# A change to a kernel

A Trainium2 kernel in raw Bass. Each change is traced through the code before it is run; then its result is given, and at the end why.

## The inputs

From the reference program:

~~~python
kernel_name = 'mk_adaln_d2_jaxref_r8_c3ef0d'
~~~

The reference program's inputs, by name, type and shape:

~~~text
L0_attn_x: float32 [8, 512, 128]
L0_attn_Wqkv: float32 [128, 384]
L0_attn_bqkv: float32 [384]
L0_attn_Wout: float32 [128, 128]
L0_attn_bout: float32 [128]
L0_ffn_w_gate: float32 [352, 128]
L0_ffn_w_up: float32 [352, 128]
L0_ffn_w_down: float32 [128, 352]
L0_c: float32 [8, 128]
L0_wmod: float32 [128, 768]
L1_attn_w_qkv: float32 [384, 128]
L1_attn_b_qkv: float32 [384]
L1_attn_w1_write: float32 [64, 128]
L1_attn_w2_write: float32 [64, 128]
L1_attn_w1_read: float32 [64, 128]
L1_attn_w2_read: float32 [64, 128]
L1_attn_w_out: float32 [128, 128]
L1_attn_b_out: float32 [128]
L1_attn_decay_logits: float32 [16]
L1_attn_bias_scale: float32 [16]
L1_ffn_w1_w: float32 [512, 128]
L1_ffn_w1_s: float32 [512]
L1_ffn_w2_w: float32 [512, 128]
L1_ffn_w2_s: float32 [512]
L1_ffn_h1_w: float32 [512, 512]
L1_ffn_h1_s: float32 [512]
L1_ffn_h2_w: float32 [512, 512]
L1_ffn_h2_s: float32 [512]
L1_ffn_w3_w: float32 [128, 512]
L1_ffn_w3_s: float32 [128]
L1_c: float32 [8, 128]
L1_wmod: float32 [128, 768]
~~~

## The kernel

This version passes the check below. Parts that the changes do not touch are left out, as marked.

~~~python
from contextlib import ExitStack
import concourse.bass as bass
import numpy as np
from concourse import mybir
F32 = mybir.dt.float32
F16 = mybir.dt.float16
BF16 = mybir.dt.bfloat16
I32 = mybir.dt.int32
ACT = mybir.ActivationFunctionType
ALU = mybir.AluOpType
AX = mybir.AxisListType
P = 128
B, T, D = 8, 512, 128
NT = T // P
FF = 352
HID = 512
NO = HID // P
H, DH = 16, 8
NL = 6
# ... lines 20 to 24 left out
def tiles(ap, n=NT):
    return ap.rearrange("p (t c) -> p t c", t=n)
def over(ap, n):
    return ap.rearrange("p (o c) -> p o c", o=1).to_broadcast([ap.shape[0], n, ap.shape[1]])
def each(ap, n):
    return ap.rearrange("p (c o) -> p c o", o=1).to_broadcast([ap.shape[0], ap.shape[1], n])
# ... lines 31 to 33 left out
class Chip:
    def __init__(self, nc, ctx):
        self.nc, self.ctx = nc, ctx
        self.pe, self.dve, self.act, self.pool, self.sp = nc.tensor, nc.vector, nc.scalar, nc.gpsimd, nc.sync
# ... lines 38 to 40 left out
    def sb(self, name, cols, dt=F32, rows=P, at=None):
        return (at or self.ctx).enter_context(self.nc.sbuf_tensor(name, [rows, cols], dt))[:, :]
    def banks(self, i, n):
        return self.psum[:, i * 512:(i + n) * 512]
    def signals(self, stage, names, at=None):
        return [(at or self.ctx).enter_context(self.nc.semaphore(f"{stage}_{n}")) for n in names.split()]
# ... lines 47 to 57 left out
        sb = c.sb
        self.X = sb("X", B * T)
        self.ident, self.identh, self.maskh, self.neghalf = sb("ident", P), sb("identh", P, BF16), sb("maskh", P, BF16), sb("neghalf", P)
        self.chan = {n: sb(n, B) for n in ("ca0", "sa0", "ca1", "sa1", "cb1", "sb1")}
        self.rows = {2: sb("rows2", B * len(GROUPS[2]) * D)}
# ... lines 63 to 70 left out
def norm_dve(dve, sh, b, xh, sig, free=()):
# ... lines 72 to 104 left out
def prepare(c, t, sh):
    pe, dve, act, pool, sp, bank = c.pe, c.dve, c.act, c.pool, c.sp, c.bank
    own = ExitStack()
    with own:
# ... lines 109 to 112 left out
        sb = lambda *a, **k: c.sb(*a, at=own, **k)
# ... lines 114 to 126 left out
        parts, mid = (sb(n, len(order) * D, dt=BF16, rows=W3) for n in ("parts", "mid"))
        pick = sb("pick", B, dt=BF16, rows=W3)
        part = lambda n: full[:, order.index(n) * D:(order.index(n) + 1) * D]
# ... lines 130 to 240 left out
def attention0(c, t, sh):
    pe, dve, act, pool, sp, bank = c.pe, c.dve, c.act, c.pool, c.sp, c.bank
    own = ExitStack()
    with own:
        sb = lambda *a, **k: c.sb(*a, at=own, **k)
# ... lines 246 to 252 left out
        s_pv, s_out, s_rsum, s_proj, s_Y, s_add, s_bias = c.signals("1", "pv out rsum proj Y add bias", own)
# ... lines 254 to 259 left out
        psA, psS, psP, psO, psY = bank[0:2], bank[2:4], bank[4:6], bank[6], bank[7]
# ... lines 261 to 455 left out
def quantise_dve(dve, src, n, tmps, s_step, k, before=(), before_tmps=()):
    amax, scale, inv, u, w = (x[:, 0:m] for x, m in zip(tmps, (n, n, n, n * 16, n * 16)))
# ... lines 458 to 460 left out
    dve.tensor_reduce(amax, tiles(src, n), AX.X, ALU.max, apply_absolute_value=True).then_inc(s_step, 1)
# ... lines 462 to 488 left out
def quantise_pool(pool, dst, n, tmps, s_step, k, s_out, before=()):
    scale, u = tmps[1][:, 0:n], tmps[3][:, 0:n * 16]
# ... lines 491 to 494 left out
def ffn0(c, t, sh):
    pe, dve, act, pool, sp, bank = c.pe, c.dve, c.act, c.pool, c.sp, c.bank
    own = ExitStack()
    with own:
        sb = lambda *a, **k: c.sb(*a, at=own, **k)
        FP = 3 * P
        HALVES = 2 * B
        s_w, s_pad = c.signals("2", "w pad")
        s_wstep, s_wq, s_wturn, s_wT = c.signals("2", "wstep wq wturn wT")
# ... lines 504 to 521 left out
        half = lambda x: h_[x // 2 % 2][:, x % 2 * 2 * FF:(x % 2 + 1) * 2 * FF]
# ... lines 523 to 538 left out
        def rows_dve(b):
# ... lines 540 to 551 left out
            dve.tensor_scalar(sh.ve, tiles(sh.mv)[:, :, 1], EPS, None, ALU.add).then_inc(s_ve, 1)
# ... lines 553 to 562 left out
        def rows_pool(b):
# ... lines 564 to 575 left out
            pool.tensor_tensor(tiles(m), tiles(xh), over(sh.row("cb0", b), NT), ALU.mult).then_inc(s_hm, 1)
            pool.wait_ge(s_hm, 2 * b + 1)
            pool.tensor_tensor(tiles(m), tiles(m), over(sh.row("sb0", b), NT), ALU.add).then_inc(s_hm, 1)
# ... lines 579 to 597 left out
        def hidden_act(b):
# ... lines 599 to 602 left out
            act.activation(xqT, psT, ACT.Copy).then_inc(s_xqT, 1)
# ... lines 604 to 635 left out
        def on_pe():
            def weights_pe():
                for k, n in enumerate(names):
                    yield from blank(9)
                    pe.wait_ge(s_wq, k + 1)
# ... lines 641 to 676 left out
        def on_act():
            def weights_act():
                for k, n in enumerate(names):
                    yield from blank(10)
                    act.wait_ge(s_wturn, k + 1)
                    act.activation(wT[n], psH[k % 2][:, 0:FP], ACT.Copy).then_inc(s_wT, 1)
                    yield
            def keep_tile(x, i):
# ... lines 685 to 687 left out
                act.activation(hqT[i], psH[i][:, 0:FP], ACT.Copy).then_inc(s_kept, 1)
# ... lines 689 to 701 left out
        def on_dve():
            def residual(b):
# ... lines 704 to 706 left out
                dve.tensor_tensor(tiles(Y), tiles(psY), over(sh.row("gb0", b), NT), ALU.mult).then_inc(s_Y, 1)
# ... lines 708 to 725 left out
        def on_pool():
            first(rows_pool, hidden_pool, weights_pool)
            for x in range(HALVES + 1):
# ... lines 729 to 739 left out
                if x < HALVES:
# ... lines 741 to 747 left out
def attention1(c, t, sh):
    nc, pe, dve, act, pool, sp, bank = c.nc, c.pe, c.dve, c.act, c.pool, c.sp, c.bank
    own = ExitStack()
    with own:
        sb = lambda *a, **k: c.sb(*a, at=own, **k)
        SCALE = float(DH) ** -0.5
# ... lines 754 to 764 stand in the diff
        SEG = NT + NP
        MAX_UNIT = 2.0 ** 15
# ... lines 767 to 772 stand in the diff
        s_LT, s_raw, s_dec32, s_rawlo, s_d16, s_dlo = c.signals("3", "LT raw dec32 rawlo d16 dlo")
        s_wstd, s_wline = c.signals("3", "wstd wline")
        s_fetch = c.signals("3", "fetch0 fetch1 fetch2 fetch3")
        s_inc, s_wq, s_own, s_ra, s_off, s_rb, s_rc, s_mx = c.signals("3", "inc wq own ra off rb rc mx")
        s_split, s_mT, s_mrow = c.signals("3", "split mT mrow")
        s_mset = c.signals("3", "mset0 mset1")
# ... lines 779 to 806 stand in the diff
        mrow = [sb(f"mrow{i}", P, dt=F16, rows=3 * G * NT) for i in range(2)]
        mleft, ident16 = sb("mleft", G * NT), sb("ident16", P, dt=F16)
        oS, O, oT = (sb(n, T) for n in ("oS", "O", "3oT"))
        Y = oT
        rs = sb("rs", 4 * NT)
        lg, bs = sb("lg", H), sb("bs", H)
        lgc, bsc = sb("lgc", 1, rows=NR), sb("bsc", 1, rows=NR)
        psD, psX, psDT, psXT, psO, psA = bank[0], c.banks(1, 2), bank[3], c.banks(4, 2), bank[6], bank[7]
        psM = psXT[0:3 * G * NT, NP * P:(NP + 1) * P]
# ... lines 816 to 827 stand in the diff
            return next((b for b in range(B) if rows_slot(b) + after == n), None)
        def sides(make):
            begun = {b: make(b) for b in range(1, B)}
            def go(n):
                for b in begun:
                    if n >= H * (b - 1) - AHEAD:
                        step(begun[b])
            for n in range(-AHEAD, 0):
                go(n)
            return go
        def on_sp():
            for dst, src in ((wqkv, t["wqkv1"]), (bqk, t["bqk1"]), (wl, t["wl"])):
                sp.dma_start(dst, src).then_inc(s_w, 16)
            for dst, src in ((lg, t["lg"].partition_broadcast(P)), (lgc, t["lgc"]), (bs, t["bs"].partition_broadcast(P)), (bsc, t["bsc"]), (wo, t["wo1"])):
                sp.dma_start(dst, src).then_inc(s_wb, 16)
            def blocks(n, p, r0, r1):
                return scr[n][p][r0:r1].rearrange("r h t -> (r h) t")
            def keep_std(b):
                p = b % 2
                sp.wait_ge(s_std, 2 * b + 2)
                if b >= 2:
# ... lines 849 to 855 stand in the diff
                    sp.dma_start(blocks("a", p, 0, 2 * DH)[:, off[a]:off[a + 1]].rearrange("(k p) t -> p k t", k=2), s4[:, 2:4, 0:P * a]).then_inc(s_wstd, 16)
                    sp.dma_start(blocks("a", p, 2 * DH, 3 * DH)[:, off[a]:off[a + 1]], s4[:, 2, 0:P * a]).then_inc(s_wstd, 16)
            def keep_lines(b):
# ... lines 859 to 878 stand in the diff
                sp.dma_start(QO[g % RING][R_LINES:R_MAX, :], mrow[g % 2]).then_inc(s_mset[g % 2], 16)
            sp.wait_ge(s_zero, 1 + 4 * RING)
            for i in range(RING):
                sp.dma_start(KB[i][R_LINES:R_MAX, :], units).then_inc(s_ones, 16)
                for x in range(2):
# ... lines 884 to 890 stand in the diff
            fetch(1)
            keep_std(1)
            for g in range(GROUPS_):
# ... lines 894 to 902 stand in the diff
            yield from blank(3)
            pe.wait_ge(s_xh, b + 1)
# ... lines 905 to 945 left out
        def operands_dve(b):
# ... lines 947 to 957 left out
            dve.tensor_scalar(nmean, tiles(sh.mv)[:, :, 0], -1.0, None, ALU.mult)
            dve.tensor_scalar(sh.ve, tiles(sh.mv)[:, :, 1], EPS, None, ALU.add).then_inc(s_ve, 1)
            yield from blank(10)
            dve.wait_ge(s_sq, b + 1)
            dve.tensor_reduce(n2.rearrange("p (s h) -> p s h", s=8), sq.rearrange("p (s i h) -> p s h i", s=8, i=NL), AX.X, ALU.add).then_inc(s_n2, 1)
# ... lines 963 to 967 left out
            for j in range(2):
                ps, hi, lo = psA[0:NR, :], part(raw, 2 - 2 * j), part(raw, 3 - 2 * j)
                dve.wait_ge(s_raw, 2 * b + j + 1)
                if j == 0:
# ... lines 972 to 980 stand in the diff
        def operands_act(b):
            yield from blank(3)
# ... lines 983 to 985 left out
            for i in range(NT):
                a_ = act.activation(xh[:, i * D:(i + 1) * D], sh.x(b)[:, i * D:(i + 1) * D], ACT.Identity, bias=shift[:, i:i + 1], scale=sh.rstd[:, i:i + 1])
            a_.then_inc(s_xh, 1)
# ... lines 989 to 992 left out
            act.activation(hT[:, 1:T + 1], psA, ACT.Identity, bias=sh.chan["sa1"][:, b:b + 1], scale=sh.chan["ca1"][:, b:b + 1]).then_inc(s_hT, 1)
            yield
            for j in range(2):
                act.wait_ge(s_qkmm, 2 * b + j + 1)
                if j == 0 and b:
                    act.wait_ge(s_L, b)
# ... lines 999 to 1007 stand in the diff
                act.wait_ge(s_line, 2 * b + s + 1)
                if s == 0 and b:
                    act.wait_ge(s_mult, 2 * b)
                    act.wait_ge(s_dlo, 2 * b)
                act.activation(part(cp, s), psA, ACT.Copy).then_inc(s_cp, 1)
                yield
            yield from blank(6)
# ... lines 1015 to 1025 stand in the diff
            pool.wait_ge(s_ve, b + 1)
            if b:
                pool.wait_ge(s_xh, b)
# ... lines 1029 to 1032 left out
            for j in range(2):
# ... lines 1034 to 1036 left out
                pool.tensor_copy(part(std, 2 * j), x32[j]).then_inc(s_hi, 1)
                pool.wait_ge(s_hi, 2 * b + j + 1)
                pool.tensor_tensor(part(std, 2 * j + 1), x32[j], part(std, 2 * j), ALU.subtract).then_inc(s_std, 1)
                yield
            yield from blank(2)
            points = cp.rearrange("p (t f c h) -> p t f c h", t=NT, f=4, c=4)
            Mv = M.rearrange("p (s w i h) -> p s w i h", s=8, w=2, i=NL)
# ... lines 1044 to 1046 left out
            for j in range(2):
                p1, p2 = points[:, :, 2 * j], points[:, :, 2 * j + 1]
                for x, i0 in ((0, 0), (1, 3), (2, 5)):
                    n = 3 - x
                    one = lambda q: q[:, :, x:x + 1, :].to_broadcast([P, NT, n, H])
                    to = Mv[:, NT * j:NT * (j + 1), :, i0:i0 + n, :]
# ... lines 1053 to 1063 left out
            pool.tensor_tensor(Lv[:, r, 2], Mv[:, r, 1, 3], Mv[:, r, 0, 3], ALU.subtract)
            pool.tensor_tensor(Lv[:, r, 3], Mv[:, r, 1, 2], Mv[:, r, 0, 2], ALU.subtract).then_inc(s_L, 1)
            pool.wait_ge(s_L, b + 1)
            if b:
                pool.wait_ge(s_d16, 2 * b)
# ... lines 1069 to 1071 left out
            for i in range(3):
                for k, (x_, y_) in enumerate(((rn, rn), (nh, n2))):
# ... lines 1074 to 1078 left out
                pool.wait_ge(s_newton, 12 * b + 4 * i + 4)
                if i < 2:
                    yield
# ... lines 1082 to 1090 stand in the diff
                i, h = place(n)
                return x[i][:, h * T + a * P:h * T + (a + 1) * P]
            def decayed(n, k, a):
                i, h = place(n)
                at = h * KX + off[a] + k * P
                return KA[i][:, at:at + P]
            def incidences(n):
                if n % G == 0:
                    pe.wait_ge(s_fetch[n // G % RING], 64 * (n // H + 1))
# ... lines 1100 to 1113 stand in the diff
                for x, (k, a) in enumerate(BY_ROW):
                    m = pe.matmul(psX[:, x * P:(x + 1) * P], block(QO, n, a), decayed(n, k, a), start=True, stop=True, skip_group_check=True)
                m.then_inc(s_off, 1)
            def incidences_by_key(n):
# ... lines 1118 to 1131 stand in the diff
                if n:
                    pe.wait_ge(s_expo, n)
                for x, (k, a) in enumerate(PAIRS):
                    m = pe.matmul(psXT[:, x * P:(x + 1) * P], decayed(n, k, a), block(QO, n, a), start=True, stop=True, skip_group_check=True)
                m.then_inc(s_offT, 1)
            def turn_maxima(g):
                pe.wait_ge(s_split, 5 * (g + 1))
                if g:
                    pe.wait_ge(s_mrow, g)
                pe.matmul(psM, m16[g % 2], ident16, start=True, stop=True).then_inc(s_mT, 1)
            def values(q, k):
                b = q // 4
                if k == 0:
                    pe.wait_ge(s_expd, G * (q + 1))
                    pe.wait_ge(s_expo, G * (q + 1))
                    if q:
                        pe.wait_ge(s_O, q)
                at, first = k * P, NT + sum(NT - 1 - x for x in range(k))
                for c0, c1, e0 in ((at, at + P, at), (at + P, T, first * P)):
                    if c0 < c1:
# ... lines 1152 to 1158 stand in the diff
            def turn_out(q):
                pe.wait_ge(s_oS, q + 1)
                for i in range(NT):
                    m = pe.transpose(psO[:, i * P:(i + 1) * P], oS[:, i * P:(i + 1) * P], sh.ident)
# ... lines 1163 to 1177 left out
                    m = pe.matmul(psA[:, i * D:(i + 1) * D], oT[:, i * P:(i + 1) * P], wo, start=True, stop=True)
                m.then_inc(s_proj, 1)
# ... lines 1180 to 1217 stand in the diff
                if b is not None:
                    turn_rows(b)
                b = rows_at(n, 1)
# ... lines 1221 to 1235 stand in the diff
                dve.tensor_reduce(tiles(mo[g % 2][:, x * NT * NT:(x + 1) * NT * NT])[:, :, 0], tiles(psD), AX.X, ALU.max).then_inc(s_ra, 1)
            def largest_below(n):
                g, x = divmod(n, G)
                to = tiles(mo[g % 2][:, x * NT * NT:(x + 1) * NT * NT])
                dve.wait_ge(s_off, n + 1)
                dve.tensor_reduce(to[:, 2:4, 1:3], psX[:, 0:T].rearrange("p (a k c) -> p a k c", a=2, k=2), AX.X, ALU.max).then_inc(s_rb, 1)
                dve.tensor_reduce(mo[g % 2][:, x * NT * NT + 5:x * NT * NT + 16:10], tiles(psX[:, T:NP * P], 2), AX.X, ALU.max).then_inc(s_rc, 1)
                if x == G - 1:
                    dve.wait_ge(s_rc, n + 1)
                    if g >= 2:
                        dve.wait_ge(s_split, 5 * (g - 1))
                    dve.tensor_reduce(mx[g % 2], tiles(mo[g % 2], G * NT), AX.X, ALU.max).then_inc(s_mx, 1)
            def normalise(q):
                g4 = q % 4
                pv = psO.rearrange("p (i j e) -> p i j e", i=NT, j=4)
                rv = rs.rearrange("p (i j o) -> p i j o", i=NT, j=4)
                dve.wait_ge(s_oT, q + 1)
                dve.reciprocal(rv, pv[:, :, :, DH:DH + 1]).then_inc(s_rcp, 1)
                dve.wait_ge(s_rcp, q + 1)
                if g4 == 0 and q:
                    dve.wait_ge(s_OT, q // 4)
                dve.tensor_tensor(O.rearrange("p (i j e) -> p i j e", i=NT, j=H)[:, :, 4 * g4:4 * g4 + 4, :],
                                  pv[:, :, :, 0:DH], rv.to_broadcast([P, NT, 4, DH]), ALU.mult).then_inc(s_O, 1)
            def residual(b):
# ... lines 1260 to 1262 left out
                dve.tensor_tensor(tiles(Y), tiles(psA), over(sh.row("ga1", b), NT), ALU.mult).then_inc(s_Y, 1)
            dve.memset(units, MAX_UNIT).then_inc(s_zero, 1)
            for i in range(RING):
                for x in (QO, KB, KC, KA):
                    dve.memset(x[i].bitcast(I32), 0).then_inc(s_zero, 1)
            dve.wait_ge(s_sig, 1)
# ... lines 1269 to 1276 stand in the diff
            dve.tensor_scalar(bqk[:, 0:1], bqk[:, 0:1], SCALE, None, ALU.mult)
            dve.tensor_copy(ident16, sh.ident)
# ... lines 1279 to 1318 stand in the diff
                act.wait_ge(s_offT, n + 1)
                if n >= NE:
                    act.wait_ge(s_pv, (n - NE) // G + 1)
# ... lines 1322 to 1328 stand in the diff
                    act.wait_ge(s_mset[g % 2], 16 * (g // 2))
                act.activation(mrow[g % 2], psM, ACT.Copy).then_inc(s_mrow, 1)
            def gather(q):
                act.wait_ge(s_pv, q + 1)
                if q:
                    act.wait_ge(s_oT, q)
                act.activation(oS, psO, ACT.Copy).then_inc(s_oS, 1)
            def keep_rows(b):
# ... lines 1337 to 1339 left out
                act.activation(oT, psA, ACT.Copy).then_inc(s_rows, 1)
            act.wait_ge(s_wb, 80)
            act.activation(lg, lg, ACT.Sigmoid)
            act.activation(lgc, lgc, ACT.Sigmoid).then_inc(s_sig, 1)
            act.wait_ge(s_clamp, 1)
            act.activation(lg, lg, ACT.Ln)
            act.activation(lgc, lgc, ACT.Ln).then_inc(s_ln, 1)
            act.wait_ge(s_ln, 1)
# ... lines 1348 to 1373 stand in the diff
                done = 5 * g
                pool.wait_ge(s_mx, g + 1)
                if g >= 2:
                    pool.wait_ge(s_mT, g - 1)
                pool.tensor_scalar(mleft, mx[g % 2], -1.0 / MAX_UNIT, None, ALU.mult).then_inc(s_split, 1)
                pool.wait_ge(s_split, done + 1)
                pool.tensor_copy(parts[0], mleft).then_inc(s_split, 1)
                pool.wait_ge(s_split, done + 2)
                pool.tensor_tensor(mleft, mleft, parts[0], ALU.subtract).then_inc(s_split, 1)
                pool.wait_ge(s_split, done + 3)
                pool.tensor_copy(parts[1], mleft).then_inc(s_split, 1)
                pool.wait_ge(s_split, done + 4)
                pool.tensor_tensor(parts[2], mleft, parts[1], ALU.subtract).then_inc(s_split, 1)
            flag = dict(allow_small_or_imprecise_dtypes=True)
            pool.iota(Dq, pattern=[[1, P]], base=0, channel_multiplier=0, **flag)
            pool.iota(Dk, pattern=[[-1, KX // 2]], base=KX // 2, channel_multiplier=0, **flag)
            for x in past:
                g_ = pool.memset(x, 1.0)
            g_.then_inc(s_past, 1)
            pool.iota(D0[1], pattern=[[1, P]], base=0, channel_multiplier=-1, **flag)
# ... lines 1394 to 1410 stand in the diff
                    pool.wait_ge(s_bias, b + 1)
                    pool.tensor_tensor(sh.x(b), sh.x(b), Y, ALU.add).then_inc(s_add, 1)
# ... lines 1413 to 1418 left out
def ffn1(c, t, sh, out):
    pe, dve, act, pool, sp, bank = c.pe, c.dve, c.act, c.pool, c.sp, c.bank
    own = ExitStack()
    with own:
        sb = lambda *a, **k: c.sb(*a, at=own, **k)
        s_w, s_wa = c.signals("4", "w wa")
        s_whi, s_wlo, s_wmax, s_some, s_any, s_flag, s_seen = c.signals("4", "whi wlo wmax some any flag seen")
        norm = c.signals("4", "stats aggr ve rstd xh")
        s_stats, s_aggr, s_ve, s_rstd, s_xh = norm
        s_xT, s_h32, s_hhi, s_hlo = c.signals("4", "xT h32 hhi hlo")
        s_gate, s_up, s_sil, s_gated, s_hid, s_gelu, s_hi, s_lo = c.signals("4", "gate up sil gated hid gelu hi lo")
        s_proj, s_Y, s_add, s_store = c.signals("4", "proj Y add store")
        width = {"w1": HID, "w2": HID, "h1": NO * HID, "h2": NO * HID, "w3": NO * D}
# ... lines 1432 to 1439 left out
        Y = sb("4Y", T)
        psT, psY, ps = bank[0], bank[1], bank[2:8]
# ... lines 1442 to 1460 left out
        def on_sp():
            for n in ("w1", "w2"):
                sp.dma_start(w32[n], t[n]).then_inc(s_w, 16)
            for n in ("h1", "w3"):
                sp.dma_start(tiles(w32[n]), t[n].rearrange("(k p) o -> p k o", p=P)).then_inc(s_w, 16)
            for n in sc:
                sp.dma_start(sc[n], t[n]).then_inc(s_w, 16)
            for b in range(B):
                sp.wait_ge(s_add, b + 1)
                sp.dma_start(out[b:b + 1].rearrange("o (t p) c -> p (o t) c", p=P), tiles(sh.x(b))).then_inc(s_store, 16)
# ... lines 1471 to 1480 left out
        def normed_dve(b):
# ... lines 1482 to 1488 left out
            dve.tensor_tensor(hT[p][1], h32[p], hT[p][0], ALU.subtract).then_inc(s_hlo, 1)
            yield
        def normed_act(b):
# ... lines 1492 to 1496 left out
            act.activation(hT[p][0], h32[p], ACT.Copy).then_inc(s_hhi, 1)
# ... lines 1498 to 1502 left out
        def on_pe():
# ... lines 1504 to 1521 left out
            def rows(x, k, at=0, n=T):
                return [y[:, k * T + at:k * T + at + n] for y in x]
            for pair in range(B // 2):
                side = both(normed_pe, pair + 1)
                for s in range(2):
                    b = 2 * pair + s
                    for o in range(NO):
# ... lines 1529 to 1532 left out
                        passes(ps[bank_of(pair, k)], [(column(wt["w1"], 0, o), hT[s])]).then_inc(s_gate, 1)
                        emptied(pe, pair, k + 1)
                        passes(ps[bank_of(pair, k + 1)], [(column(wt["w2"], 0, o), hT[s])]).then_inc(s_up, 1)
                        step(side)
                for l, w in enumerate(("h1", "h2")):
                    for s in range(2):
                        for o in range(NO):
# ... lines 1540 to 1543 left out
                            passes(ps[bank_of(pair, k)], [(column(wt[w], j, o), rows(act_[s][l], j)) for j in range(NO)]).then_inc(s_hid, 1)
# ... lines 1545 to 1555 left out
        def on_act():
            act.dma_start(tiles(w32["h2"]), t["h2"].rearrange("(k p) o -> p k o", p=P)).then_inc(s_wa, 16)
# ... lines 1558 to 1560 left out
            for n, i in pieces:
                act.activation(wt[n][0][:, i:i + HID], w32[n][:, i:i + HID], ACT.Copy).then_inc(s_whi, 1)
                step(side, 2)
            step(side, 24)
            def split(pair, layer, s, o):
                f = split_of(pair, layer, s, o)
                act.wait_ge(s_gated, 8 * pair + 4 * s + o + 1) if layer == 0 else act.wait_ge(s_gelu, 16 * pair + 8 * (layer - 1) + 4 * s + o + 1)
                act.activation(act_[s][layer % 2][0][:, o * T:(o + 1) * T], f32_[f % 3], ACT.Copy).then_inc(s_hi, 1)
            for pair in range(B // 2):
                side = both(normed_act, pair + 1)
                for s in range(2):
                    for o in range(NO):
# ... lines 1573 to 1576 left out
                        act.activation(g_[(8 * pair + n) % 3], ps[bank_of(pair, 2 * n)], ACT.Silu, scale=sc["w1s"][:, o:o + 1]).then_inc(s_sil, 1)
# ... lines 1578 to 1581 left out
                for l, scale in enumerate(("h1s", "h2s")):
                    for s in range(2):
                        for o in range(NO):
# ... lines 1585 to 1587 left out
                            act.activation(f32_[f % 3], ps[bank_of(pair, 16 + n)], ACT.Gelu, scale=sc[scale][:, o:o + 1]).then_inc(s_gelu, 1)
# ... lines 1589 to 1591 left out
        def on_dve():
            side = both(normed_dve, 0)
            for j, (n, i) in enumerate(pieces):
                hi, lo, full = (x[:, i:i + HID] for x in (*wt[n], w32[n]))
                dve.wait_ge(s_whi, j + 1)
                dve.tensor_tensor(lo, full, hi, ALU.subtract).then_inc(s_wlo, 1)
# ... lines 1598 to 1606 left out
            dve.tensor_scalar(flag, any_, 0.0, None, ALU.is_gt).then_inc(s_flag, 1)
            def split(pair, layer, s, o):
# ... lines 1609 to 1611 left out
                dve.tensor_tensor(lo, f32_[f % 3], hi, ALU.subtract).then_inc(s_lo, 1)
            for pair in range(B // 2):
                side = both(normed_dve, pair + 1)
                for s in range(2):
                    for o in range(NO):
# ... lines 1617 to 1623 left out
                        dve.scalar_tensor_tensor(f32_[f % 3], ps[bank_of(pair, 2 * n + 1)], sc["w2s"][:, o:o + 1], g_[(8 * pair + n) % 3], ALU.mult, ALU.mult).then_inc(s_gated, 1)
# ... lines 1625 to 1631 left out
                for s in range(2):
# ... lines 1633 to 1636 left out
                    dve.tensor_tensor(tiles(Y), tiles(psY), over(sh.row("gb1", b), NT), ALU.mult).then_inc(s_Y, 1)
# ... lines 1638 to 1697 left out
~~~

## The check

Each version is built for the chip and then run in the instruction-level simulator with its race detector on. The run must end, and the outputs must be finite and agree with the reference within bounds. A version can fail by a data race, a semaphore race, a deadlock, NaN or inf, wrong values, a read of memory that it has not written, or a refusal by the build. The simulator fills memory that was never written with NaN and refuses most reads of bytes that still belong to an earlier tile. The race detector takes semaphore waits and drains, with what follows from them, as order. Queue order serves between TensorE's matmuls and transposes, except in the row-tile case below; on another engine it does not order a compute instruction's write after an earlier compute instruction's read, whatever the distance. It also counts as data races, when nothing orders them, two engines on one PSUM bank and 32-partition quadrant, reads included; two matmuls from different row tiles of one tiling mode into one bank and quadrant; and two Pool instructions in which different Q7 cores both read or both write the same 16 partitions, the cores being counted from each operand's start partition. A wait on an engine's compute instruction covers its earlier compute instructions. Most reads of SBUF or PSUM bytes last written under another tensor's name are refused, padding included.

## Change 1, to the kernel above

~~~diff
--- before.py
+++ after.py
@@ -754,11 +754,13 @@
         NR, KX = NL * H, T * (NT - 1) // 2
         VH = DH + 1
         NP4 = 4 * 4 * H
-        HEADS, G, RING, LAG = B * H, 4, 4, 8
+        HEADS, G, RING, LAG, NV = B * H, 4, 4, 8, 3
         GROUPS_ = HEADS // G
         LAST = HEADS + LAG + 4 * G
-        R_STD, R_DEC, R_LINES = 3 * DH, 3 * DH + 3 * NL, 3 * DH + 6 * NL
+        R_NEAR = 3 * NL
+        R_STD, R_DEC, R_LINES = R_NEAR + 3 * DH, R_NEAR + 3 * DH + 3 * NL, R_NEAR + 3 * DH + 6 * NL
         R_MAX = R_LINES + 3
+        HB = P // 2
         PAIRS = [(k, a) for k in range(NT) for a in range(k + 1, NT)]
         BY_ROW = [(0, 2), (1, 2), (0, 3), (1, 3), (0, 1), (2, 3)]
         NP = len(PAIRS)
@@ -767,6 +769,7 @@
         off = [P * a * (a - 1) // 2 for a in range(NT + 1)]
         s_w, s_wb, s_edge = c.signals("3", "w wb edge")
         s_iota, s_sig, s_clamp, s_ln, s_dk, s_dec, s_zero, s_ones, s_W, s_Wm, s_past = c.signals("3", "iota sig clamp ln dk dec zero ones W Wm past")
+        s_arg, s_half, s_mask = c.signals("3", "arg half mask")
         s_stats, s_aggr, s_ve, s_rstd, s_shift, s_xh = c.signals("3", "stats aggr ve rstd shift xh")
         s_xT, s_hT, s_qkmm, s_x32, s_hi, s_std = c.signals("3", "xT hT qkmm x32 hi std")
         s_vmm, s_vv, s_line, s_cp, s_mult, s_L, s_sq, s_n2, s_rn, s_newton, s_Ln = c.signals("3", "vmm vv line cp mult L sq n2 rn newton Ln")
@@ -779,28 +782,33 @@
         s_incT, s_wk, s_ownT, s_offT, s_expd, s_expo = c.signals("3", "incT wk ownT offT expd expo")
         s_pv, s_oS, s_oT, s_rcp, s_O, s_OT, s_rows, s_proj, s_Y, s_add, s_bias = c.signals("3", "pv oS oT rcp O OT rows proj Y add bias")
         scr = {n: nc.dram_tensor(f"scr_{n}", [2, r, H, w], F16, kind="Internal").ap()
-               for n, r, w in (("q", R_MAX, T), ("k", R_STD + 3 * NL, T), ("a", R_DEC, KX))}
+               for n, r, w in (("q", R_MAX, T), ("k", R_STD + 3 * NL, T), ("a", R_DEC - R_NEAR, KX))}
         hT, xh = sb("3hT", T + 1), sb("3xh", T)
         std = sb("std", 4 * T, dt=F16)
         raw = sb("raw", 4 * T, dt=F16, rows=NR)
         dq, dk = sb("dq", 2 * T, dt=F16, rows=NR), sb("dk", 2 * KX, dt=F16, rows=NR)
-        vv = [sb(f"vv{i}", NT * H * VH + 32) for i in range(3)]
+        dqn, dkn = sb("dqn", T, dt=F16, rows=NR), sb("dkn", T, dt=F16, rows=NR)
+        vv = [sb(f"vv{i}", NT * H * VH + 32) for i in range(NV)]
         M, L, sq, cp = sb("M", 8 * 2 * NR), sb("L", 8 * NR), sb("sq", 8 * NR), sb("cp", NT * NP4)
         x32 = [M[:, i * T:(i + 1) * T] for i in range(2)]
         dk32, dq32 = sq[0:NR, 0:KX], cp[0:NR, 0:T]
+        dqn32, dkn32 = cp[0:NR, T:T + NT * HB], cp[0:NR, T + NT * HB:T + 2 * NT * HB]
         n2, rn, nh = (sb(n, 8 * H) for n in ("n2", "rn", "nh"))
         wqkv, wl, wo, bqk = sb("3wqkv", 3 * D), sb("wl", NP4), sb("3wo", D), sb("3bqk", 2)
         nmean, shift = sb("3nmean", NT), sb("3shift", NT)
-        W, WT = sb("W", H * P), sb("WT", H * P)
+        W, WT = sb("W", H * HB), sb("WT", H * HB)
+        maskq, maskk = sb("maskq", P, dt=BF16), sb("maskk", HB, dt=BF16)
         Dq, Dk = sb("Dq", P, rows=NR), sb("Dk", KX // 2, rows=NR)
         QO = [sb(f"QO{i}", G * T, dt=F16) for i in range(RING)]
         KB = [sb(f"KB{i}", G * T, dt=F16) for i in range(RING)]
         KC = [sb(f"KC{i}", G * T, dt=F16) for i in range(RING)]
         KA = [sb(f"KA{i}", G * KX, dt=F16) for i in range(RING)]
-        ET = [sb(f"ET{i}", SEG * P) for i in range(7)]
+        ET = [sb(f"ET{i}", SEG * P) for i in range(8)]
         NE = len(ET)
         units = ET[0][0:3, 0:G * T // 2].bitcast(F16)
-        D0, past = ([ET[x][:, i * P:(i + 1) * P] for i in range(2)] for x in (1, 2))
+        D0, past = ([ET[x][:, T + i * P:T + (i + 1) * P] for i in range(2)] for x in (1, 2))
+        D0h, pasth = ([ET[x][:, T + 2 * P + i * HB:T + 2 * P + (i + 1) * HB] for i in range(2)] for x in (1, 2))
+        cut = ET[3][:, T:T + HB].bitcast(BF16)
         mo = [sb(f"mo{i}", G * NT * NT) for i in range(2)]
         mx = [sb(f"mx{i}", G * NT) for i in range(2)]
         m16 = [sb(f"m16{i}", 3 * G * NT, dt=F16) for i in range(2)]
@@ -816,12 +824,14 @@
         part = lambda x, i, w=T: x[:, i * w:(i + 1) * w]
         rows_of = lambda x, n: x.rearrange("p (k t) -> p k t", k=n)
         hnow = lambda i: hT[:, 1 + i * P:1 + (i + 1) * P]
+        half = lambda x, i: tiles(x)[:, :, i * HB:(i + 1) * HB]
+        HALVES = (slice(0, HB), slice(HB, P))
         def place(n):
             return n // G % RING, n % G
         def group_at(n, after):
             q, r = divmod(n - after - G - LAG, G)
             return q if r == 0 and 0 <= q < GROUPS_ else None
-        AHEAD = 10
+        AHEAD = 11
         def rows_slot(b):
             return H * b + 31
         def rows_at(n, after):
@@ -849,7 +859,7 @@
                     for i in range(RING):
                         sp.wait_ge(s_fetch[i], 64 * (b - 1))
                 s4 = rows_of(std, 4)
-                for n, k0, twice in (("q", 0, (DH, 0)), ("k", 2, (0, 2 * DH))):
+                for n, k0, twice in (("q", 0, (R_NEAR + DH, R_NEAR)), ("k", 2, (R_NEAR, R_NEAR + 2 * DH))):
                     sp.dma_start(blocks(n, p, twice[0], twice[0] + 2 * DH).rearrange("(k p) t -> p k t", k=2), s4[:, k0:k0 + 2, :]).then_inc(s_wstd, 16)
                     sp.dma_start(blocks(n, p, twice[1], twice[1] + DH), part(std, k0)).then_inc(s_wstd, 16)
                 for a in range(1, NT):
@@ -859,20 +869,23 @@
                 p = b % 2
                 sp.wait_ge(s_dlo, 2 * b + 2)
                 sp.wait_ge(s_rawlo, 2 * b + 2)
-                for n, r0, x, first_twice in (("a", R_STD, rows_of(dk, 2), False), ("k", R_STD, rows_of(raw, 4)[:, 2:4], False),
+                for n, r0, x, first_twice in (("a", 3 * DH, rows_of(dk, 2), False), ("k", R_STD, rows_of(raw, 4)[:, 2:4], False),
                                               ("q", R_STD, rows_of(dq, 2), True), ("q", R_DEC, rows_of(raw, 4)[:, 0:2], True)):
                     two, one = (r0 + NL, r0) if first_twice else (r0, r0 + 2 * NL)
                     sp.dma_start(blocks(n, p, two, two + 2 * NL).rearrange("(k p) t -> p k t", k=2), x).then_inc(s_wline, 16)
                     sp.dma_start(blocks(n, p, one, one + NL), x[:, 0, :]).then_inc(s_wline, 16)
+                for n, x, z, parts in (("k", dkn, 0, (0, 1, 0)), ("q", dqn, 1, (0, 0, 1))):
+                    for i, hilo in enumerate(parts):
+                        sp.dma_start(half(blocks(n, p, NL * i, NL * (i + 1)), z), tiles(part(x, hilo, T // 2))).then_inc(s_wline, 16)
             def fetch(g):
                 i, b = g % RING, g // RING
                 if g % RING == 0:
                     sp.wait_ge(s_wstd, 160 * (b + 1))
-                    sp.wait_ge(s_wline, 128 * (b + 1))
+                    sp.wait_ge(s_wline, 224 * (b + 1))
                 if g >= RING:
                     sp.wait_ge(s_ownT, G * (g - RING + 1))
                     sp.wait_ge(s_offT, G * (g - RING + 1))
-                for dst, r0, n, k0, k1 in ((QO, 0, "q", 0, R_MAX), (KC, R_DEC, "k", R_STD, R_DEC), (KB, 0, "k", 0, R_STD), (KA, 0, "a", 0, R_DEC)):
+                for dst, r0, n, k0, k1 in ((QO, 0, "q", 0, R_MAX), (KC, R_DEC, "k", R_STD, R_DEC), (KB, 0, "k", 0, R_STD), (KA, R_NEAR, "a", 0, R_DEC - R_NEAR)):
                     sp.dma_start(dst[i][r0:r0 + k1 - k0, :].rearrange("p (h t) -> p h t", h=G), scr[n][b % 2][k0:k1, G * i:G * (i + 1), :]).then_inc(s_fetch[i], 16)
             def set_maxima(g):
                 sp.wait_ge(s_mrow, g + 1)
@@ -884,7 +897,10 @@
                     sp.dma_start(KA[i][R_LINES:R_MAX, x * G * KX // 2:(x + 1) * G * KX // 2], units[:, 0:G * KX // 2]).then_inc(s_ones, 16)
                 for p in range(2):
                     sp.dma_start(scr["q"][p][R_LINES:R_MAX, G * i:G * (i + 1), :], KC[0][0:3, :].rearrange("p (h t) -> p h t", h=G)).then_inc(s_ones, 16)
-            sp.wait_ge(s_ones, 5 * RING * 16)
+            for n in ("q", "k"):
+                for p in range(2):
+                    sp.dma_start(scr[n][p][0:R_NEAR].rearrange("r (g h) t -> (r g) (h t)", g=H // G), KC[0][0:R_NEAR * H // G, :]).then_inc(s_ones, 16)
+            sp.wait_ge(s_ones, 5 * RING * 16 + 64)
             keep_std(0)
             keep_lines(0)
             fetch(0)
@@ -894,9 +910,9 @@
                 b, x = divmod(g, RING)
                 if x == 2 and b + 1 < B:
                     keep_lines(b + 1)
-                set_maxima(g)
                 if g + 2 < GROUPS_:
                     fetch(g + 2)
+                set_maxima(g)
                 if x == 2 and b + 2 < B:
                     keep_std(b + 2)
         def operands_pe(b):
@@ -972,9 +988,11 @@
                     if b:
                         dve.wait_ge(s_dlo, 2 * b)
                     for a in range(1, NT):
-                        v = dve.tensor_tensor(dk32[:, off[a]:off[a + 1]], ps[:, 0:P * a], Dk[:, KX // 2 - P * a:], ALU.mult)
+                        dve.tensor_tensor(dk32[:, off[a]:off[a + 1]], ps[:, 0:P * a], Dk[:, KX // 2 - P * a:], ALU.mult)
+                    v = dve.tensor_tensor(tiles(dkn32), half(ps, 0), over(Dk[:, KX // 2 - HB:], NT), ALU.mult)
                 else:
-                    v = dve.tensor_tensor(tiles(dq32), tiles(ps), over(Dq, NT), ALU.mult)
+                    dve.tensor_tensor(tiles(dq32), tiles(ps), over(Dq, NT), ALU.mult)
+                    v = dve.tensor_tensor(tiles(dqn32), half(ps, 1), over(Dq[:, 0:HB], NT), ALU.mult)
                 v.then_inc(s_dec32, 1)
                 dve.tensor_tensor(lo, ps, hi, ALU.subtract).then_inc(s_rawlo, 1)
                 yield from blank(2)
@@ -999,9 +1017,9 @@
                 act.activation(x32[j], psA, ACT.Identity, bias=bqk[:, j:j + 1], scale=SCALE if j == 0 else 1.0).then_inc(s_x32, 1)
                 yield
             act.wait_ge(s_vmm, b + 1)
-            if b >= 3:
-                act.wait_ge(s_pv, 4 * (b - 2))
-            act.activation(vv[b % 3][:, 0:NT * H * VH].rearrange("p (i h e) -> p i h e", i=NT, h=H)[:, :, :, 0:DH],
+            if b >= NV:
+                act.wait_ge(s_pv, 4 * (b - NV + 1))
+            act.activation(vv[b % NV][:, 0:NT * H * VH].rearrange("p (i h e) -> p i h e", i=NT, h=H)[:, :, :, 0:DH],
                            psA.rearrange("p (i h e) -> p i h e", i=NT, h=H), ACT.Copy).then_inc(s_vv, 1)
             yield
             for s in range(2):
@@ -1015,11 +1033,12 @@
             for j in range(2):
                 act.wait_ge(s_LT, 2 * b + j + 1)
                 if j == 0 and b:
-                    act.wait_ge(s_wline, 128 * b)
+                    act.wait_ge(s_wline, 224 * b)
                 act.activation(part(raw, 2 - 2 * j), psA[0:NR, :], ACT.Copy).then_inc(s_raw, 1)
                 yield
                 act.wait_ge(s_dec32, 2 * b + j + 1)
-                act.activation(part(dk, 0, KX) if j == 0 else part(dq, 0), dk32 if j == 0 else dq32, ACT.Copy).then_inc(s_d16, 1)
+                act.activation(part(dk, 0, KX) if j == 0 else part(dq, 0), dk32 if j == 0 else dq32, ACT.Copy)
+                act.activation(part(dkn if j == 0 else dqn, 0, T // 2), dkn32 if j == 0 else dqn32, ACT.Copy).then_inc(s_d16, 1)
                 yield
         def operands_pool(b):
             yield from blank(2)
@@ -1082,9 +1101,10 @@
             pool.tensor_tensor(Lv, Lv, rn.rearrange("p (s o h) -> p s o h", s=8, o=1).to_broadcast([P, 8, NL, H]), ALU.mult).then_inc(s_Ln, 1)
             yield from blank(3)
             for j in range(2):
-                width, x32_, x16 = (KX, dk32, dk) if j == 0 else (T, dq32, dq)
+                width, x32_, x16, near32, near = (KX, dk32, dk, dkn32, dkn) if j == 0 else (T, dq32, dq, dqn32, dqn)
                 pool.wait_ge(s_d16, 2 * b + j + 1)
-                pool.tensor_tensor(part(x16, 1, width), x32_, part(x16, 0, width), ALU.subtract).then_inc(s_dlo, 1)
+                pool.tensor_tensor(part(x16, 1, width), x32_, part(x16, 0, width), ALU.subtract)
+                pool.tensor_tensor(part(near, 1, T // 2), near32, part(near, 0, T // 2), ALU.subtract).then_inc(s_dlo, 1)
                 yield from blank(2)
         def on_pe():
             def block(x, n, a):
@@ -1100,14 +1120,16 @@
                 if n:
                     pe.wait_ge(s_ra, n)
                 for a in range(NT):
-                    m = pe.matmul(psD[:, a * P:(a + 1) * P], block(QO, n, a), block(KC, n, a), start=a == 0, stop=False, skip_group_check=True)
+                    for z in HALVES:
+                        m = pe.matmul(psD[z, a * P + HB:(a + 1) * P], block(QO, n, a)[:, z], block(KC, n, a)[:, z], start=a == 0, stop=False, skip_group_check=True)
                 m.then_inc(s_inc, 1)
             def on_diagonal(n):
                 pe.wait_ge(s_wq, n + 1)
                 for a in range(NT):
-                    pe.matmul(psD[:, a * P:(a + 1) * P], block(QO, n, a), block(KB, n, a), start=False, stop=False, skip_group_check=True)
-                    m = pe.matmul(psD[:, a * P:(a + 1) * P], sh.identh, sh.maskh, start=False, stop=True, skip_group_check=True)
-                m.then_inc(s_own, 1)
+                    q, k = block(QO, n, a), block(KB, n, a)
+                    pe.matmul(psD[HB:P, a * P:(a + 1) * P], q[:, HB:P], k, start=False, stop=False, skip_group_check=True)
+                    pe.matmul(psD[0:HB, a * P + HB:(a + 1) * P], q[:, 0:HB], k[:, 0:HB], start=False, stop=False, skip_group_check=True)
+                pe.matmul(tiles(psD), sh.identh, over(maskq, NT), start=False, stop=True, skip_group_check=True).then_inc(s_own, 1)
             def below(n):
                 if n:
                     pe.wait_ge(s_rc, n)
@@ -1118,14 +1140,16 @@
                 if n:
                     pe.wait_ge(s_expd, n)
                 for a in range(NT):
-                    m = pe.matmul(psDT[:, a * P:(a + 1) * P], block(KC, n, a), block(QO, n, a), start=a == 0, stop=False, skip_group_check=True)
+                    for z in HALVES:
+                        m = pe.matmul(psDT[z, a * P:a * P + HB], block(KC, n, a)[:, z], block(QO, n, a)[:, z], start=a == 0, stop=False, skip_group_check=True)
                 m.then_inc(s_incT, 1)
             def on_diagonal_by_key(n):
                 pe.wait_ge(s_wk, n + 1)
                 for a in range(NT):
-                    pe.matmul(psDT[:, a * P:(a + 1) * P], block(KB, n, a), block(QO, n, a), start=False, stop=False, skip_group_check=True)
-                    m = pe.matmul(psDT[:, a * P:(a + 1) * P], sh.maskh, sh.identh, start=False, stop=True, skip_group_check=True)
-                m.then_inc(s_ownT, 1)
+                    q, k = block(QO, n, a), block(KB, n, a)
+                    pe.matmul(psDT[0:HB, a * P:(a + 1) * P], k[:, 0:HB], q, start=False, stop=False, skip_group_check=True)
+                    pe.matmul(psDT[HB:P, a * P:a * P + HB], k[:, HB:P], q[:, HB:P], start=False, stop=False, skip_group_check=True)
+                pe.matmul(half(psDT, 0), sh.identh, over(maskk, NT), start=False, stop=True, skip_group_check=True).then_inc(s_ownT, 1)
             def below_by_key(n):
                 if n % G == 0:
                     pe.wait_ge(s_mset[n // G % 2], 16 * (n // G // 2 + 1))
@@ -1152,7 +1176,7 @@
                         for n in range(G * q, G * q + G):
                             h = n % H
                             r, v0 = 32 * (h % 4), (k * H + h) * VH
-                            m = pe.matmul(psO[r:r + 32, c0:c1], vv[b % 3][:, v0:v0 + 32], ET[n % NE][:, e0:e0 + c1 - c0],
+                            m = pe.matmul(psO[r:r + 32, c0:c1], vv[b % NV][:, v0:v0 + 32], ET[n % NE][:, e0:e0 + c1 - c0],
                                           start=c0 == 0, stop=k == NT - 1, skip_group_check=True)
                 if k == NT - 1:
                     m.then_inc(s_pv, 1)
@@ -1180,38 +1204,26 @@
             pe.wait_ge(s_w, 48)
             pe.wait_ge(s_wb, 80)
             step(operands_pe(0), 30)
-            pe.wait_ge(s_ones, 5 * RING * 16)
+            pe.wait_ge(s_ones, 5 * RING * 16 + 64)
             pe.wait_ge(s_edge, 1)
+            pe.wait_ge(s_mask, 1)
             side = sides(operands_pe)
             incidences(0)
-            below(0)
             for n in range(LAST):
                 j = n - LAG
                 if n < HEADS:
                     on_diagonal(n)
-                if 0 <= j < HEADS:
-                    on_diagonal_by_key(j)
-                if 0 <= j + 1 < HEADS:
-                    below_by_key(j + 1)
-                if n >= 5 and (n - 5) % G == 0 and (n - 5) // G < GROUPS_:
-                    turn_maxima((n - 5) // G)
-                if n + 1 < HEADS:
-                    incidences(n + 1)
-                q = group_at(n, 0)
+                q = group_at(n, 1)
                 if q is not None:
                     values(q, 0)
-                q = group_at(n, 1)
+                q = group_at(n, 2)
                 if q is not None:
                     values(q, 1)
-                q = group_at(n, 2)
+                q = group_at(n, 3)
                 if q is not None:
                     values(q, 2)
                     values(q, 3)
-                if 0 <= j + 1 < HEADS:
-                    incidences_by_key(j + 1)
-                if n + 1 < HEADS:
-                    below(n + 1)
-                q = group_at(n, 3)
+                q = group_at(n, 4)
                 if q is not None:
                     turn_out(q)
                 b = rows_at(n, 0)
@@ -1221,15 +1233,28 @@
                 if b is not None:
                     project(b)
                 side(n)
+                if 0 <= j < HEADS:
+                    incidences_by_key(j)
+                if n < HEADS:
+                    below(n)
+                if n + 1 < HEADS:
+                    incidences(n + 1)
+                if 0 <= j < HEADS:
+                    on_diagonal_by_key(j)
+                if 0 <= j + 1 < HEADS:
+                    below_by_key(j + 1)
+                g, x = divmod(n - 5, G)
+                if x == 0 and 0 <= g < GROUPS_:
+                    turn_maxima(g)
         def on_dve():
             def weigh(n):
                 h = n % H
                 dve.wait_ge(s_inc, n + 1)
-                dve.tensor_tensor(tiles(psD), tiles(psD), over(W[:, h * P:(h + 1) * P], NT), ALU.mult).then_inc(s_wq, 1)
+                dve.tensor_tensor(half(psD, 1), half(psD, 1), over(W[:, h * HB:(h + 1) * HB], NT), ALU.mult).then_inc(s_wq, 1)
             def weigh_by_key(n):
                 h = n % H
                 dve.wait_ge(s_incT, n + 1)
-                dve.tensor_tensor(tiles(psDT), tiles(psDT), over(WT[:, h * P:(h + 1) * P], NT), ALU.mult).then_inc(s_wk, 1)
+                dve.tensor_tensor(half(psDT, 0), half(psDT, 0), over(WT[:, h * HB:(h + 1) * HB], NT), ALU.mult).then_inc(s_wk, 1)
             def largest_on_diagonal(n):
                 g, x = divmod(n, G)
                 dve.wait_ge(s_own, n + 1)
@@ -1269,8 +1294,9 @@
             dve.wait_ge(s_iota, 1)
             for x in (lg, lgc):
                 dve.tensor_scalar(x, x, 2.0 ** -60, None, ALU.max)
-            for x in D0:
-                v = dve.tensor_scalar(x, x, 0.0, None, ALU.max)
+            for x, to in zip(D0, D0h):
+                for z in HALVES:
+                    v = dve.tensor_scalar(to[z, :], x[z, z], 0.0, None, ALU.max)
             v.then_inc(s_clamp, 1)
             dve.memset(hT[:, 0:1], 0.0)
             dve.wait_ge(s_w, 48)
@@ -1279,40 +1305,56 @@
             for x in mo:
                 dve.memset(x, -3e38)
             for x in vv:
-                v = dve.memset(x, 1.0)
+                dve.memset(x, 1.0)
+            for x in ET:
+                v = dve.memset(half(x[HB:P, 0:T], 0), 0.0)
             v.then_inc(s_edge, 1)
+            dve.wait_ge(s_ln, 1)
+            dve.wait_ge(s_clamp, 1)
+            for w, d in zip((W, WT), D0h):
+                dve.tensor_tensor(tiles(w, H), over(d, H), each(lg, HB), ALU.mult).then_inc(s_arg, 1)
             dve.wait_ge(s_edge, 1)
             side = operands_dve(0)
             step(side, 2)
             dve.wait_ge(s_dk, 1)
             dve.tensor_scalar(Dq, Dq, bsc, None, ALU.mult).then_inc(s_dec, 1)
-            dve.wait_ge(s_past, 2)
+            dve.wait_ge(s_past, 3)
+            for x in HALVES:
+                for y, to in zip(past, pasth):
+                    v = dve.tensor_copy(to[x, :], y[x, x])
+            v.then_inc(s_half, 1)
+            dve.memset(maskq[0:HB, 0:HB], -1e30)
+            dve.memset(maskq[HB:P, 0:HB], 0.0)
+            for x in HALVES:
+                dve.tensor_copy(maskq[x, HB:P], sh.maskh[x, x])
+                v = dve.tensor_copy(maskk[x, :], cut[x, x])
+            v.then_inc(s_mask, 1)
+            dve.wait_ge(s_half, 1)
             for i, w in enumerate((W, WT)):
                 dve.wait_ge(s_W, i + 1)
-                for h in range(H):
-                    x = w[:, h * P:(h + 1) * P]
-                    v = dve.scalar_tensor_tensor(x, x, bs[:, h:h + 1], past[i], ALU.mult, ALU.mult)
-            v.then_inc(s_Wm, 1)
+                dve.tensor_tensor(tiles(w, H), tiles(w, H), each(bs, HB), ALU.mult).then_inc(s_Wm, 1)
+                dve.wait_ge(s_Wm, 2 * i + 1)
+                dve.tensor_tensor(tiles(w, H), tiles(w, H), over(pasth[i], H), ALU.mult).then_inc(s_Wm, 1)
             dve.wait_ge(s_dec, 1)
             step(side, 30)
-            dve.wait_ge(s_Wm, 1)
+            dve.wait_ge(s_Wm, 4)
             side = sides(operands_dve)
             for n in range(LAST):
                 j = n - LAG
                 if n < HEADS:
                     weigh(n)
+                q = group_at(n, 5)
+                if q is not None:
+                    normalise(q)
+                if 0 < n <= HEADS:
+                    largest_below(n - 1)
+                if n < HEADS:
+                    largest_on_diagonal(n)
                 if 0 <= j < HEADS:
                     weigh_by_key(j)
-                if n < HEADS:
-                    largest_on_diagonal(n)
-                q = group_at(n, 4)
-                if q is not None:
-                    normalise(q)
                 b = rows_at(n, 2)
                 if b is not None:
                     residual(b)
-                if n < HEADS:
-                    largest_below(n)
                 side(n)
         def on_act():
             def below(n):
@@ -1322,7 +1364,9 @@
                 act.activation(ET[n % NE][:, T:SEG * P], psXT[:, 0:NP * P], ACT.Exp).then_inc(s_expo, 1)
             def on_diagonal(n):
                 act.wait_ge(s_ownT, n + 1)
-                act.activation(ET[n % NE][:, 0:T], psDT, ACT.Exp).then_inc(s_expd, 1)
+                to = ET[n % NE][:, 0:T]
+                act.activation(to[0:HB, :], psDT[0:HB, :], ACT.Exp)
+                act.activation(half(to[HB:P, :], 1), half(psDT[HB:P, :], 0), ACT.Exp).then_inc(s_expd, 1)
             def keep_maxima(g):
                 act.wait_ge(s_mT, g + 1)
                 if g >= 2:
@@ -1348,26 +1392,27 @@
             act.activation(Dq, Dq, ACT.Exp, scale=lgc)
             act.activation(Dk, Dk, ACT.Exp, scale=lgc).then_inc(s_dk, 1)
             for i, w in enumerate((W, WT)):
-                for h in range(H):
-                    a_ = act.activation(w[:, h * P:(h + 1) * P], D0[i], ACT.Exp, scale=lg[:, h:h + 1])
-                a_.then_inc(s_W, 1)
+                act.wait_ge(s_arg, i + 1)
+                act.activation(w, w, ACT.Exp).then_inc(s_W, 1)
             act.wait_ge(s_edge, 1)
             step(operands_act(0), 30)
             side = sides(operands_act)
             for n in range(LAST):
                 j = n - LAG
                 side(n)
-                q = group_at(n, 3)
+                q = group_at(n, 4)
                 if q is not None:
                     gather(q)
                 b = rows_at(n, 1)
                 if b is not None:
                     keep_rows(b)
                 if 0 <= j < HEADS:
-                    below(j)
                     on_diagonal(j)
-                if n >= 5 and (n - 5) % G == 0 and (n - 5) // G < GROUPS_:
-                    keep_maxima((n - 5) // G)
+                g, x = divmod(n - 5, G)
+                if x == 0 and 0 <= g < GROUPS_:
+                    keep_maxima(g)
+                if 0 <= j + 1 < HEADS:
+                    below(j + 1)
         def on_pool():
             def maxima(g):
                 parts = [part(m16[g % 2], k, G * NT) for k in range(3)]
@@ -1394,17 +1439,20 @@
             pool.iota(D0[0], pattern=[[-1, P]], base=0, channel_multiplier=1, **flag).then_inc(s_iota, 1)
             pool.wait_ge(s_past, 1)
             pool.affine_select(out=past[0], in_=past[0], compare_op=ALU.is_gt, fill=0.0, base=0, pattern=[[-1, P]], channel_multiplier=1)
-            pool.affine_select(out=past[1], in_=past[1], compare_op=ALU.is_gt, fill=0.0, base=0, pattern=[[1, P]], channel_multiplier=-1).then_inc(s_past, 1)
+            pool.affine_select(out=past[1], in_=past[1], compare_op=ALU.is_gt, fill=0.0, base=0, pattern=[[1, P]], channel_multiplier=-1)
+            pool.memset(cut, 0.0).then_inc(s_past, 1)
+            pool.wait_ge(s_past, 2)
+            pool.affine_select(out=cut, in_=cut, compare_op=ALU.is_ge, fill=-1e30, base=0, pattern=[[1, P]], channel_multiplier=-1).then_inc(s_past, 1)
             step(operands_pool(0), 30)
             side = sides(operands_pool)
             for n in range(LAST):
-                if n and n % G == 0 and n // G - 1 < GROUPS_:
-                    maxima(n // G - 1)
                 b, x = divmod(n, H)
                 if x == 0 and b < B:
                     pool.wait_ge(s_xh, b + 1)
                     pool.tensor_tensor(tiles(sh.x(b)), tiles(sh.x(b)), over(sh.row("bg1", b), NT), ALU.add).then_inc(s_bias, 1)
                 side(n)
+                if n and n % G == 0 and n // G - 1 < GROUPS_:
+                    maxima(n // G - 1)
                 b = rows_at(n, 2)
                 if b is not None:
                     pool.wait_ge(s_Y, b + 1)
~~~

### Trace

1. The diff in order, no judgement.
- Constants: `R_NEAR` = 18, so `R_STD` = 42, `R_DEC` = 60, `R_LINES` = 78, `R_MAX` = 81; `HB` = 64; `NV` = 3.
- New semaphores: `s_arg`, `s_half`, `s_mask`.
- New or resized buffers: `dqn`, `dkn`, `dqn32`/`dkn32` inside `cp`, `W`/`WT` at half width, `maskq`, `maskk`, `ET` 7 to 8, `D0h`, `pasth`, `cut` inside `ET[1..3]`.
- `AHEAD` 10 to 11.
- SP: row offsets, six near-row DMAs, zeroing of scratch rows 0:18, `fetch` before `set_maxima`.
- Operands: two further products, casts and subtractions per batch.
- PE: half-tile products in `psD`/`psDT`, one mask matmul each, new loop order.
- DVE: half weighing, setup of `W`, loop order. ACT: split Exp, loop order. Pool: `cut`, `maxima` after `side`.

2. Do the contraction rows pair up? `QO` takes scratch rows 0:81. `KB` takes rows 0:42, `KC` rows 60:78 from scratch "k" 42:60, and `KA` rows 18:60 from 42 scratch rows (24 std + 18 dk). Near query rows 0:18 meet near key rows only in `KB`; `KA` and `KC` hold memset zeros there. dq rows 42:60 meet dk in `KA`, and raw rows 60:78 meet raw in `KC`. Units sit at 78:81. The pairing is consistent.

3. Is the near product the right decay? `Dk[:, KX // 2 - HB:]` holds the exponent 64-j, and `Dq[:, 0:HB]` holds i. Their sum is the distance from key j to query 64+i. Key parts (0,1,0) against query parts (0,0,1) give hi·hi, lo·hi, hi·lo. Keys are written only in column half 0 and queries in half 1, so no other pair gets a term, provided the rest is zero.

4. Who writes the rest? `scr[n][p][0:R_NEAR]` becomes [72, 2048], filled from `KC[0][0:72, :]`, zeroed before `s_zero`. Four DMAs add 64 to the earlier 5·4·16 = 320, and both waits say `5 * RING * 16 + 64`. Later writes are issued by SP after that wait, so they are ordered.

5. DMA counts: 8 line DMAs plus 6 near DMAs give 14·16 = 224, as in `fetch` and in `act.wait_ge(s_wline, 224 * b)`. Shapes: `half(blocks(...), z)` is [96,4,64], and the source `tiles(part(x, hilo, T // 2))` is [96,4,64]. They agree.

6. `cp` now receives `dkn32` at j = 0, earlier than `dq32`. Could Pool still read `cp`? DVE waits `s_raw` 2b+1, which follows the transpose of L, hence Pool's `s_Ln`, after the multiplies. Columns end at 512+256+256 = 1024, the width of `cp`. The previous batch's subtraction is behind `dve.wait_ge(s_dlo, 2 * b)`, and ACT's next `cp` write waits `s_dlo` too. The second cast carries `s_d16` and the second subtraction `s_dlo`, covering the ones before.

7. PSUM bits in `psD`: at a = 0 both halves use `start`, each clearing its own two quadrants. The PSUM page of the Trainium skill limits the clearing to the bank and written quadrants, so neither wipes the other. Columns 64:128 are set, then weighed. `on_diagonal` adds to them in both halves; on partitions 64:128, columns 0:64 have clear bits and are overwritten. On partitions 0:64 those columns are first reached by the mask matmul, which overwrites with -1e30. No stale value reaches the maximum. All operands have 128 contraction rows, so no second row tile occurs.

8. `psDT`: columns 0:64 hold the two diagonal quarters; partitions 0:64, columns 64:128 are overwritten by `k[:, 0:HB], q`. Partitions 64:128, columns 64:128 are not written, but does anyone read them? ACT reads `psDT[0:HB, :]` and `half(psDT[HB:P, :], 0)` only. The latter goes to column half 1 of `ET`, matching queries 64:128. The remaining `ET` quarter is `dve.memset(half(x[HB:P, 0:T], 0), 0.0)` for all eight, and nothing rewrites it.

9. Does `ET` setup data collide? `units` uses partitions 0:3 of `ET[0]`, and the memset partitions 64:128. `D0`, `past`, `D0h`, `pasth` and `cut` lie at column 512 and above (up to 896 of 1280). ACT's first `below` waits `s_offT`, behind PE matmuls that waited `s_wq`, issued by DVE after the setup. Ordered.

10. Setup chain. `s_clamp` covers `D0h`; ACT takes Ln; DVE waits `s_ln` and forms two arguments; ACT waits `s_arg` 1, 2; DVE waits `s_W` 1, 2. `s_Wm` goes 1 (wait 1), 2, 3 (wait 3), 4 (wait 4). `s_past` goes 1, 2 (Pool waits), 3 (DVE waits). No wait precedes its own supplier. `cut` keeps q-k ≥ 0, correct for `[k,q]`. `maskq`/`maskk` precede `s_mask`, for which PE waits.

11. Loop cycle, n = 7: `incidences(8)` needs group 2, fetched by SP before `set_maxima(0)`; `below_by_key(0)` then needs `s_mset[0]` ≥ 16. `mx` of group 0 comes at DVE n = 4, Pool `maxima(0)` n = 4, turn and keep n = 5. In general `fetch(g+2)` waits `s_ownT` 4(g-1), met at PE n = 4g+3, while `set_maxima(g)` is needed at 4g+7. No cycle.

12. Values: q starts at n = 4q+13; `expd` of 4q+3 comes at ACT n = 4q+11. `s_pv` comes at 4q+15, where ACT's `below(4q+8)` reuses the slot; PE needs only `expo` 4q+8 there, from ACT n = 4q+14. `normalise(q-1)` at 4q+13 precedes `largest_below` and needs the turn at 4q+12. Last: normalise 141, rows 143 to 145, under `LAST` 152.

13. Bank 5 holds `psM` and part of `psXT`. PE issues `below_by_key(j+1)` and then `turn_maxima`; could ACT read `psXT` meanwhile? ACT's order is `on_diagonal(j)`, `keep_maxima`, `below(j+1)`, so its read follows `s_mT`. The next PE write waits `s_expo`, issued after `keep_maxima`. For group 0, `s_mset` closes it.

14. Pool's `maxima` now follows `side(n)`. A Pool step needing an ACT step two iterations later would lock with `keep_maxima`. The generator lines are partly left out; the printed steps show no such lead. The `AHEAD` shift moves `psA` row work from step 9 to step 10 of a side, into ACT's printed `blank(6)` by the printed yields; the waits there are left out.

15. Space: `ET` +5120 bytes, `dqn`/`dkn` +2048, masks +384, `W`/`WT` -8192. Net is a shrink of 640 bytes. PE takes broadcast bf16 moving operands of 512 and 256 columns, within one bank. DVE pairs share start partitions.

16. Weighing: no fault found. The riskiest new access is the Exp of bank 5 beside `turn_maxima`, closed by `act.wait_ge(s_mT, g + 1)` ahead of `below(j + 1)`. The remaining risk is deadlock or a `psA` order in unprinted lines. The forecast is a pass.

Verdict before the run: it passes the check (chance of passing: 82 in 100).

### Result

The version passed the check. It also gave the right result on a Trainium2 chip.

## Why change 1 passed

A near version failed with a semaphore race:

~~~text
SemaphoreRace: PE (I-3656) waits for semaphore $184 3_ones >= 320, which can be met by SP (I-3087) (incremented it to 16), SP (I-3088) (incremented it to 32), SP (I-3089) (incremented it to 48), SP (I-3090) (incremented it to 64), SP (I-3091) (incremented it to 80), SP (I-3092) (incremented it to 96), SP (I-3093) (incremented it to 112), SP (I-3094) (incremented it to 128), SP (I-3095) (incremented it to 144), SP (I-3096) (incremented it to 160), SP (I-3097) (incremented it to 176), SP (I-3098) (incremented it to 192), SP (I-3099) (incremented it to 208), SP (I-3100) (incremented it to 224), SP (I-3101) (incremented it to 240), SP (I-3102) (incremented it to 256), SP (I-3103) (incremented it [cut]
~~~

From that version to this one:

~~~diff
--- before.py
+++ after.py
@@ -1205,5 +1205,5 @@
             pe.wait_ge(s_wb, 80)
             step(operands_pe(0), 30)
-            pe.wait_ge(s_ones, 5 * RING * 16)
+            pe.wait_ge(s_ones, 5 * RING * 16 + 64)
             pe.wait_ge(s_edge, 1)
             pe.wait_ge(s_mask, 1)
@@ -1344,4 +1344,7 @@
                 if n < HEADS:
                     weigh(n)
+                q = group_at(n, 5)
+                if q is not None:
+                    normalise(q)
                 if 0 < n <= HEADS:
                     largest_below(n - 1)
@@ -1350,7 +1353,4 @@
                 if 0 <= j < HEADS:
                     weigh_by_key(j)
-                q = group_at(n, 5)
-                if q is not None:
-                    normalise(q)
                 b = rows_at(n, 2)
                 if b is not None:
~~~

The easiest break is the count on `s_ones`. SP issues five DMAs per ring slot, 5·4 = 20, worth 320. The new loop zeroing `scr[n][p][0:R_NEAR]` adds four, worth 64, so the total is 384. The near version left PE at `pe.wait_ge(s_ones, 5 * RING * 16)`. With 24 DMAs in flight on one semaphore, 320 can be reached by many mixes of increments, and the message names that wait and the SP increments that can meet it.

The rule is in the message and, in the Trainium skill's DMA page, in the statement that completion is not in issue order and that shared counts can fill early. The line `pe.wait_ge(s_ones, 5 * RING * 16 + 64)` asks for the full sum, which only all 24 can give.

The other hunks move `normalise(q)` ahead of `weigh_by_key(j)`. By the code, in the old place DVE at n = 17 would wait in `weigh_by_key(9)` for `s_incT` 10. PE issues `incidences_by_key(9)` only after `values(1, 0)`, which waits `s_O` 1 from `normalise(0)`. That is a likely deadlock, not run: the message shows only the race.

The trace in hindsight. The forecast was right. Step 4 decided it: 320 + 64, with "both waits say `5 * RING * 16 + 64`", recounted as 24 DMAs and 384. Step 12 places `normalise(q-1)` at 4q+13, which is right, but orders it only against `largest_below`; the order that matters is against `weigh_by_key`, since `values(q, 0)` stands before `incidences_by_key(j)` on PE. Step 14 rested on left-out generator lines, both for Pool's `maxima` after `side(n)` and for the `psA` order under `AHEAD = 11`. The pass settles both doubts for the simulator, and the correct run on a chip agrees.

To carry over. When DMAs are added to a semaphore that several engines wait on once for its total, recount the total and raise every such wait, unless the added DMAs are ordered after that wait or after the DMAs it counts; otherwise a wait below the full sum can be met by different DMAs.
